# A change to a kernel

A Trainium2 kernel in Tile. Each change is traced through the code before it is run; then its result is given, and at the end why.

## The inputs

The reference program's inputs, by name, type and shape:

~~~text
x: float32 [3125, 64]
src: int32 [103125]
dst: int32 [103125]
edge_type_500: int32 [103125]
edge_type_8: int32 [103125]
edge_weight: float32 [103125]
L0_gnn_edge_W: float32 [3, 129, 64]
L0_gnn_edge_b: float32 [3, 64]
L0_gnn_node_W: float32 [3, 128, 64]
L0_gnn_node_b: float32 [3, 64]
L1_gnn_W_enc: float32 [64, 64]
L1_gnn_b_enc: float32 [64]
L1_gnn_W_rel: float32 [8, 64, 64]
L1_gnn_W_self: float32 [64, 64]
L1_gnn_bias: float32 [64]
L2_gnn_W1l: float32 [64, 64]
L2_gnn_b1: float32 [64]
L2_gnn_W1r: float32 [64, 64]
L2_gnn_W2l: float32 [64, 64]
L2_gnn_b2: float32 [64]
L2_gnn_W2r: float32 [64, 64]
L3_gnn_relation_embed: float32 [500, 64]
L3_gnn_ln_gamma: float32 [2, 64]
L3_gnn_ln_beta: float32 [2, 64]
L3_gnn_W_h: float32 [2, 64, 128]
L3_gnn_W_t: float32 [2, 64, 128]
L3_gnn_W_r: float32 [2, 64, 128]
L3_gnn_att_h: float32 [2, 2, 64]
L3_gnn_att_t: float32 [2, 2, 64]
L3_gnn_att_r: float32 [2, 2, 64]
L3_gnn_W_o: float32 [2, 128, 64]
~~~

## The kernel

This version passes the check below. Parts that the changes do not touch are left out, as marked.

~~~python
from contextlib import ExitStack
import concourse.bass as bass
import concourse.tile as tile
from concourse import mybir, bass_isa
from concourse.bass import ds
from concourse.masks import make_identity
dt = mybir.dt
F32, F16, BF, F8, I32, U8 = dt.float32, dt.float16, dt.bfloat16, dt.float8e4, dt.int32, dt.uint8
ALU = mybir.AluOpType
AF = mybir.ActivationFunctionType
AX = mybir.AxisListType
PSUM = bass.MemoryType.PSUM
DRAM = bass.MemoryType.DRAM
N = 3125
E = 103125
NB = 25
NP = NB * 128
ET = 806
EP = ET * 128
D = 64
def general(tc, io, out):
    nc = tc.nc
    with ExitStack() as ctx:
        cp = ctx.enter_context(tc.tile_pool(name="g_const", bufs=1))
        wp = ctx.enter_context(tc.tile_pool(name="g_work", bufs=1))
# ... lines 26 to 50 left out
        ewd = padded("ew", "edge_weight", F32, zeros[0:1, 0:EP - E])
# ... lines 52 to 161 left out
        wrel = wp.tile([64, 8, D], F32, name="g_wrel")
# ... lines 163 to 339 left out
        nc.sync.dma_start(out[3072:N, :], hn[0:53, 24, :])
WARM = 7
SCH = 198
NJ = 49
# ... lines 344 to 360 stand in the diff
    return mybir.DependencyInfo(mybir.DependencyClass.NoSync, mybir.DependencyReason.DATA)
class L0Pipe:
    GR = ((0, 7), (7, 6), (13, 7), (20, 6))
# ... lines 364 to 369 stand in the diff
        f, nc = self.f, self.f.nc
        t0, n = self.GR[g]
        pre = f.psP.tile([128, 7, 64], F32, name="tmp")
        nc.tensor.matmul(pre.rearrange("p a b -> p (a b)"), self.ew, f.m1[self.l][:, g * 7:g * 7 + 7, :].rearrange("p a f -> p (a f)"),
                         start=True, stop=False, skip_group_check=True)
        for q in range(n):
            tl = t0 + q
            i = tl if tl < 25 else self.j // 2
            oo = pre[:, q, :]
            s, d = self.ST[:, tl, :], self.DT[:, tl, :]
# ... lines 380 to 388 stand in the diff
        t0, n = self.GR[g]
# ... lines 390 to 395 stand in the diff
            self.first = False
class Fast:
    def __init__(self, tc, io, out, dbg=None, upto=99):
        self.tc, self.nc, self.io, self.out, self.dbg, self.upto = tc, tc.nc, io, out, dbg, upto
        self.gens = []
    def dma(self, o, i):
        return self.nc.sync.dma_start(o, i)
    def put(self, o, i):
        return self.nc.scalar.dma_start(o, i)
    def flag_ge(self, dst, src_max, lim):
        t = self.small.tile([128, 1], F32, name="fl")
# ... lines 407 to 415 stand in the diff
        with tc.tile_pool(name="f_flag", bufs=1) as fpool:
            self.flags = fpool.tile([128, 16], F32, name="flags")
            self.nc.vector.memset(self.flags, 0.0)
# ... lines 419 to 421 left out
    def main(self):
        tc = self.tc
        with ExitStack() as ctx:
            self.octx = ctx
            self.bctx = ctx.enter_context(ExitStack())
            self.cp = ctx.enter_context(tc.tile_pool(name="f_const", bufs=1))
            self.dp = ctx.enter_context(tc.tile_pool(name="f_dram", bufs=1, space=DRAM))
# ... lines 429 to 433 left out
    def fallback(self, force=False):
        tc, nc = self.tc, self.nc
        with tc.tile_pool(name="fb", bufs=1) as fp:
# ... lines 437 to 446 left out
    def consts(self):
# ... lines 448 to 462 left out
        self.id16 = cp.tile([128, 128], F16, name="id16")
        nc.vector.tensor_copy(self.id16, self.ident)
        self.lse = cp.tile([128, NB, 4], F32, name="lse_sb")
# ... lines 466 to 469 left out
    def phase_a(self):
        tc, nc, io, dp = self.tc, self.nc, self.io, self.dp
        self.ewd = dp.tile([128, NJ, 128], F16, name="ewd")
        self.ohd = dp.tile([3, NJ, 128, RB], F8, name="ohd")
# ... lines 474 to 480 left out
        with ExitStack() as ctx:
            ap = self.ap = ctx.enter_context(tc.tile_pool(name="a_keep", bufs=1))
            self.P = [ap.tile([128, NB, D], F16, name=f"P{k}") for k in range(2)]
            self.Pn = [ap.tile([128, NB, D], F16, name=f"Pn{k}") for k in range(2)]
            self.Q = ap.tile([128, NJ, D], F16, name="Qa")
# ... lines 486 to 488 left out
            for t in self.yb:
                nc.gpsimd.memset(t, 0.0)
# ... lines 491 to 496 stand in the diff
                tmp = c2.enter_context(tc.tile_pool(name="a_tmp", bufs=5, space=PSUM))
                self.psR = c2.enter_context(tc.tile_pool(name="a_psR", bufs=2, space=PSUM))
# ... lines 499 to 501 left out
                sk = c2.enter_context(tc.tile_pool(name="s_keep", bufs=1))
                self.recf = sk.tile([128, 7, 812], F16, name="recf")
                self.ij = sk.tile([128, 2, 812], F16, name="iV")
                self.jk = sk.tile([128, 812], F16, name="jk")
                self.av = sk.tile([128, 812], F16, name="av")
# ... lines 507 to 512 stand in the diff
                self.skd = [sk.tile([128, 128], F16, name=f"SD{k}") for k in range(3)]
                self.sk = [sk.tile([128, 128], F16, name=f"SK{k}") for k in range(3)]
                self.tt = [sk.tile([128, 4, 128], F16, name=f"TT{k}") for k in range(2)]
                self.scanp = c2.enter_context(tc.tile_pool(name="s_scan", bufs=2))
                self.ring = c2.enter_context(tc.tile_pool(name="s_ring", bufs=RINGB))
                self.wq = c2.enter_context(tc.tile_pool(name="s_wq", bufs=2))
                with ExitStack() as c3:
                    self.prologue(c3)
                self.shadow()
# ... lines 522 to 528 stand in the diff
                nc.gpsimd.memset(self.zst, 0.0)
# ... lines 530 to 538 stand in the diff
                    self.psA = c2.enter_context(tc.tile_pool(name="r_psA", bufs=2, space=PSUM))
                    self.l0_rest()
    def prologue(self, ctx):
        tc, nc, io = self.tc, self.nc, self.io
        pp = ctx.enter_context(tc.tile_pool(name="p_tmp", bufs=1))
# ... lines 544 to 550 left out
        x0 = pp.tile([128, NB, D], F32, name="x0p")
# ... lines 552 to 579 left out
        for k, key in enumerate(("L0_gnn_edge_b", "L0_gnn_node_b")):
# ... lines 581 to 607 left out
        nc.vector.tensor_scalar(id64, self.id16, 64.0, None, op0=ALU.mult)
# ... lines 609 to 612 left out
        bt = [pp.tile([128, 896], I32, name=f"bt{k}") for k in range(2)]
# ... lines 614 to 616 left out
        nc.vector.tensor_scalar(bt[0], sB, 7, None, op0=ALU.arith_shift_right)
# ... lines 618 to 684 left out
        self.hist = m[:, 2:4]
# ... lines 686 to 691 stand in the diff
        rowid = pp.tile([128, 2], F32, name="rowid")
        nc.vector.tensor_scalar(rowid[:, 1:2], self.pid[:, 2:3], 12.5, None, op0=ALU.is_gt)
# ... lines 694 to 699 left out
        nc.scalar.activation(bad, bad, AF.Relu, accum_out=m[:, 1:2])
        nc.scalar.activation(ewB, ewB, AF.Square, accum_out=m[:, 4:5])
# ... lines 702 to 754 left out
        th = pp.tile([128, 4, 256], F32, name="rth")
# ... lines 756 to 783 left out
        sq = pp.tile([128, 128], F32, name="secsq")
        hi = pp.tile([128, 128], F16, name="sechi")
        lo = pp.tile([128, 128], F32, name="seclo")
# ... lines 787 to 789 left out
        nc.vector.tensor_tensor(sq[q], c, c, op=ALU.mult)
        nc.vector.tensor_copy(hi[q], sq[q])
        nc.vector.tensor_tensor(lo[q], sq[q], hi[q], op=ALU.subtract)
# ... lines 793 to 796 left out
        nc.vector.tensor_tensor(c, sq[q], lo[q], op=ALU.add)
# ... lines 798 to 815 left out
        self.one1 = self.cp.tile([128, 4], F32, name="one1")
# ... lines 817 to 819 left out
        nc, sp = self.nc, self.scanp
# ... lines 821 to 848 left out
    def rank_to(self, nseg):
        nc, sp = self.nc, self.scanp
        nseg = min(nseg, len(self.scan_segs))
        self.scan_to(nseg)
        while self.rank_done < nseg:
            self.rank_done += 1
            if self.rank_done == 1:
                continue
            k0, n, c0, c1, mk = self.scan_q.pop(0)
            nch = c1 - c0
            pr = self.psT.tile([128, 8, 4], F32, name="tmp")
            for q in range(n):
                nc.tensor.matmul(pr[:, q, :], mk[:, q * 128:(q + 1) * 128], self.sel, start=True, stop=True)
            rv = pr[:, 0:n, c0:c1].rearrange("p k c -> p c k")
            def cols(t):
                o = c0 * SCH + k0
# ... lines 865 to 880 stand in the diff
        self.dma(wf, self.io["L0_gnn_edge_W"][l, 128:129, :].to_broadcast([128, D]))
        self.flag_ge(self.flags[:, 4:5], self.absmax(wf), 100.0)
        wh = self.small.tile([128, D], F16, name="wh")
        nc.vector.tensor_copy(wh, wf)
        nc.vector.tensor_tensor(wh[64:128, :], wf[64:128, :], wh[64:128, :], op=ALU.subtract)
        nc.gpsimd.tensor_tensor(self.m1[l], self.msk.unsqueeze(2).to_broadcast([128, 28, D]), wh.unsqueeze(1).to_broadcast([128, 28, D]), op=ALU.mult)
    def pq_tables(self, l, ys, b, P, Q):
# ... lines 888 to 892 left out
        for q, j in enumerate(js):
            for hh in range(2):
                self.lin(p[hh * 64:hh * 64 + 64, 1 + q, :], ys[:, q * 64:q * 64 + 64], w["wd"])
        nc.scalar.copy(P[0][:, b, :], p[:, 0, :])
        nc.vector.tensor_tensor(P[1][:, b, :], p[:, 0, :], P[0][:, b, :], op=ALU.subtract)
# ... lines 898 to 906 stand in the diff
        for _ in range(n):
            keep = []
            for g in self.gens:
                if next(g, True) is None:
# ... lines 911 to 978 left out
    def a1(self, j):
# ... lines 980 to 982 left out
        T = self.tt[j % 2]
# ... lines 984 to 1005 left out
    def a2(self, j):
# ... lines 1007 to 1010 left out
        g(T[:, 1, 0:96].rearrange("p (a b) -> p a b", b=32)[:, :, 0:TJ], rj[:, 0:1, :].to_broadcast([128, 3, TJ]))
# ... lines 1012 to 1014 left out
        p = self.psT.tile([128, 4, 128], F32, name="tmp")
# ... lines 1016 to 1023 stand in the diff
        nc.scalar.copy(ew, p[:, 2, :])
# ... lines 1025 to 1034 stand in the diff
    def a3(self, j, part):
        nc = self.nc
        B, rj = self.B[j], self.rj[j]
        if part == 0:
            oh3 = self.wp.tile([128, 3, TJ, 128], F8, name="oh3")
            dec = self.wp.tile([128, DEC], F8, name="dec")
            self.oh[j] = dict(oh3=oh3, ST=oh3[:, 0], DT=oh3[:, 1], SE=oh3[:, 2], dec=dec,
                              DE=dec[:, 0:TJ * 64].rearrange("p (a b) -> p a b", b=64), C=dec[:, TJ * 64:].rearrange("p (a b) -> p a b", b=64))
        o = self.oh[j]
        if part in (0, 1):
            main = o["ST" if part == 0 else "DT"]
            nc.vector.tensor_scalar(main.rearrange("p a b -> p (a b)"), B[part], self.pid1[:, part:part + 1], None, op0=ALU.is_equal, saturate=False)
        elif part == 2:
            TB = self.wp.tile([128, TJ, 128], F16, name="TB", bufs=1)
            o["TB"] = TB
            nc.vector.tensor_scalar(TB.rearrange("p a b -> p (a b)"), B[2], self.pid1[:, 0:1], None, op0=ALU.is_equal)
    def de_part(self, j, k):
        nc = self.nc
        o = self.oh[j]
        t0, n = L0Pipe.GR[k]
        p = self.psT.tile([128, 7, 64], F32, name="tmp")
        nc.tensor.matmul(p[:, 0:n, :].rearrange("p a b -> p (a b)"), self.skd[j % 3], self.secd[:, t0:t0 + n, :].rearrange("p a b -> p (a b)"), start=True, stop=True)
        nc.scalar.activation(o["DE"][:, t0:t0 + n, :], p[:, 0:n, :], AF.Relu, bias=self.one1[:, 0:1], saturate=False)
# ... lines 1058 to 1076 left out
        SE, DE = o["SE"], o["DE"]
# ... lines 1078 to 1117 left out
    def shadow(self):
        tc, nc = self.tc, self.nc
        with ExitStack() as ctx:
# ... lines 1121 to 1137 left out
            def bit(j, k, n=5):
# ... lines 1139 to 1147 left out
                self.rank_to(q + RAHEAD)
                self.m_to(m)
                self.mm_to(m - 1)
            aggs, pend = None, None
            for j in range(2):
# ... lines 1153 to 1162 stand in the diff
                o = self.oh[s]
                pipe = L0Pipe(self, 0, s, o["ST"], o["DT"], o["DE"], self.ew.pop(s), self.P, self.Q)
                pipe.pre(0)
# ... lines 1166 to 1212 left out
                for tl in range(TJ):
                    mm = nc.tensor.matmul(agg[:, 64:128], self.ones8, o["DE"][:, tl, :], start=False, stop=(tl == TJ - 1), skip_group_check=True)
                    if tl == 0:
                        tc.add_manual_dep(mm.ins, pipe.lead.ins.name, nosync(), reason="one start per bank")
# ... lines 1217 to 1219 left out
                if s == 0:
                    self.pq_check(self.P, self.Q)
# ... lines 1222 to 1227 stand in the diff
                self.stores(s)
                del self.rj[s], self.B[s]
# ... lines 1230 to 1235 stand in the diff
                if "xTn" in self.dbg:
                    for b in range(NB):
                        t = self.wq.tile([128, 128], F16, name="rowt")
                        self.dma(t, self.xTd[1][b])
                        t2 = self.wq.tile([128, 128], F32, name="dbgt")
# ... lines 1241 to 1246 left out
    def stream(self, pool, j, names, de=False):
        r = []
        for k in names:
            t = pool.tile([128, TJ, 128], F8, name="m" + k)
            self.dma(t.rearrange("p a b -> p (a b)"), self.ohd[("ST", "DT", "SE").index(k), j])
            r.append(t)
        if de:
            t = pool.tile([128, TJ, 64], F8, name="mDE")
            self.dma(t.rearrange("p a b -> p (a b)"), self.ded[j, :, 0:TJ * 64])
            r.append(t)
        return r
# ... lines 1258 to 1260 left out
    def ln_steps(self, pool, t, dst):
        nc = self.nc
        nb = t.shape[1]
        st = pool.tile([128, 4, 4], F32, name="lnst", bufs=4)
        cx = pool.tile([128, 4, D], F32, name="lncx", bufs=3)[:, 0:nb]
        sq = pool.tile([128, 4, D], F32, name="lnsq", bufs=3)[:, 0:nb]
# ... lines 1267 to 1278 left out
    def l0_rest(self):
        tc, nc = self.tc, self.nc
        with ExitStack() as ctx:
            sp = ctx.enter_context(tc.tile_pool(name="r_s", bufs=4))
            self.mp = ctx.enter_context(tc.tile_pool(name="r_m", bufs=4))
# ... lines 1284 to 1286 left out
            self.build_m1(1)
            st = {}
# ... lines 1289 to 1304 stand in the diff
            def agg(l, j, g):
                pipe = st[(l, j)]
                pipe.agg(g)
                if g == 0 and st.get("pend") is not None:
                    b, aggs, pl = st["pend"]
# ... lines 1310 to 1316 left out
                if j % 2 == 0:
                    st["aggs"] = wp.tile([128, 128], F32, name="aggs")
# ... lines 1319 to 1352 left out
    def lin(self, o, sT, w, bias=None, start=True, stop=True):
# ... lines 1354 to 1363 left out
    def b_setup(self):
        nc, io, dp = self.nc, self.io, self.dp
        self.bp = bp = self.bctx.enter_context(self.tc.tile_pool(name="b_keep", bufs=1, side="right"))
        self.xh = bp.tile([128, NB, D], F32, name="xh")
        self.tab = [bp.tile([128, NB, 128], F16, name=f"tab{k}") for k in range(2)]
        self.sT = [bp.tile([128, NB, 128], F16, name=f"sT{k}") for k in range(2)]
        self.tmx = bp.tile([128, 24], F32, name="tmx")
        nc.vector.memset(self.tmx, 0.0)
        self.wenc = self.stack2(bp, "wenc", io["L1_gnn_W_enc"], D)
# ... lines 1373 to 1381 stand in the diff
        nc = self.nc
        b0, nb = 4 * g, (4 if g < 6 else 1)
        bs = slice(b0, b0 + nb)
        x = self.x0[:, bs, :]
        yield from self.ln_steps(self.nwp, x, x)
# ... lines 1387 to 1416 left out
    def phase_b(self):
        tc, nc, io = self.tc, self.nc, self.io
        with ExitStack() as ctx:
            bp = ctx.enter_context(tc.tile_pool(name="b_w", bufs=1))
            psT = ctx.enter_context(tc.tile_pool(name="b_psT", bufs=2, space=PSUM))
            psH = ctx.enter_context(tc.tile_pool(name="b_psH", bufs=2, space=PSUM))
            psG = ctx.enter_context(tc.tile_pool(name="b_psG", bufs=4, space=PSUM))
# ... lines 1424 to 1453 left out
    def l1(self, ctx, psT, psG, psH):
        tc, nc, io = self.tc, self.nc, self.io
        sp = ctx.enter_context(tc.tile_pool(name="l1_s", bufs=3))
        wp = ctx.enter_context(tc.tile_pool(name="l1_w", bufs=2))
        op = ctx.enter_context(tc.tile_pool(name="l1_oh", bufs=8))
        tab, xh, x2 = self.tab[0], self.xh, self.x2
        bt = [dict(j=j, g0=g0, n=min(4, TJ - g0)) for j in range(NJ) for g0 in range(0, TJ, 4)]
        cur = {}
        def gather(b):
# ... lines 1463 to 1469 left out
            ST = cur["ST"]
            G = psG.tile([128, 4, 128], F32, name="G")
            for k in range(b["n"]):
                tl = b["g0"] + k
# ... lines 1474 to 1477 left out
            for k in range(b["n"]):
                tl = b["g0"] + k
# ... lines 1480 to 1482 left out
        def conv(b):
# ... lines 1484 to 1486 left out
        def hmm(b):
            j = b["j"]
            if b["g0"] == 0:
                cur["H"] = psH.tile([128, 512], F32, name="H")
            H = cur["H"]
            for k in range(b["n"]):
                tl = b["g0"] + k
                nc.tensor.matmul(H, b["Gs"][:, k, :], b["oh"][k], start=(tl == 0), stop=(tl == TJ - 1))
# ... lines 1495 to 1503 stand in the diff
                return
            bb = j // 2
# ... lines 1506 to 1519 stand in the diff
            self.adv()
        self.drain()
    def load_C(self, l, c):
        nj = 8 if c < 6 else 1
        C = self.cp2.tile([128, 8, NB * 64], F8, name="C")
        self.dma(C[:, 0:nj, :], self.ded[c * 8:c * 8 + nj, :, TJ * 64:].rearrange("j p c -> p j c"))
        self.Cs[(l, c)] = C
    def l2(self, psT, psG, psH):
        tc, nc, io = self.tc, self.nc, self.io
        x2 = self.x2
        def main(l, c):
            nj = 8 if c < 6 else 1
            C = self.Cs.pop((l, c))
            a = psG.tile([128, 512], F32, name="G")
# ... lines 1534 to 1541 left out
        def post(l, c, ag):
            wl, wr, bias = self.w2[l]
# ... lines 1544 to 1568 left out
            if l == 0:
                self.drain()
# ... lines 1571 to 1586 stand in the diff
            for q in range(7):
                r.append((7 * q, 7 * q + 7, 4 * ig, 4, ig * 196 + q * 28, [(j, 4 * ig + k) for j in range(7 * q, 7 * q + 7) for k in range(4)]))
            r.append((8 * ig, 8 * ig + 8, 25, 1, 1225 + ig * 8, [(j, j // 2) for j in range(8 * ig, 8 * ig + 8)]))
# ... lines 1590 to 1594 left out
    def load_piece(self, pool, name, tb, piece):
        j0, j1, t0, nt, _, tiles = piece
        t = pool.tile([128, 28, 128], F8, name=name)
        n = len(tiles)
        self.dma(t[:, 0:n, :].rearrange("p (j k) c -> p j (k c)", k=nt), self.ohd[tb, j0:j1, :, t0 * 128:(t0 + nt) * 128].rearrange("j p c -> p j c"))
# ... lines 1600 to 1606 stand in the diff
        nc, io, wp = self.nc, self.io, self.nwp
        wf = wp.tile([128, 2, 128], F32, name="whtf")
# ... lines 1609 to 1617 left out
        self.dma(gb[:, 0, :], io["L3_gnn_ln_gamma"][l:l + 1, :].to_broadcast([128, D]))
        self.dma(gb[:, 1, :], io["L3_gnn_ln_beta"][l:l + 1, :].to_broadcast([128, D]))
        self.dma(wo, io["L3_gnn_W_o"][l])
# ... lines 1621 to 1627 stand in the diff
        nc, wp = self.nc, self.nwp
        w2, att, gb, wo = self.nw
        b0, nb = 4 * g, (4 if g < 6 else 1)
        h = wp.tile([128, 4, D], F32, name="hg", bufs=3)[:, 0:nb]
        yield from self.ln_steps(wp, cur[:, b0:b0 + nb, :], h)
# ... lines 1633 to 1647 left out
        th = wp.tile([128, 2, 512], F32, name="th")
# ... lines 1649 to 1659 left out
    def node_scores(self, l):
        nc, wp, scn = self.nc, self.nwp, self.scn
        se = wp.tile([128, NB, 2], F32, name="se")
        ct = wp.tile([128, 2, 2], F32, name="ct")
        nc.scalar.activation(se, scn[:, :, 2:4], AF.Exp)
# ... lines 1665 to 1687 stand in the diff
            for o, t in ((v[0:64, :, q, :], hi), (v[64:128, :, q, :], lo)):
                self.nc.vector.tensor_copy(o, t[q * 64:q * 64 + 64])
    def batches(self, nb):
        r = []
        for ig in range(7):
            ps = self.pieces(ig)
            for k, p in enumerate(ps):
                n = len(p[5])
                st = nb if n % 7 else 7
# ... lines 1697 to 1701 left out
    def iteration(self, l, it, cur, ent):
        nc, wp, gp, sp = self.nc, self.cwp, self.cgp, self.csp
# ... lines 1704 to 1707 left out
        zin = self.zst if it == 0 else self.zt[(it - 1) % 2]
        zout = self.zt[it % 2]
        ex, rz = self.ex, self.rz
        bt = self.batches(4 if it == 0 else 8)
        def gather(b):
            if b["g0"] == 0:
                b["T"] = [self.load_piece(sp, "c" + k, i, b["p"]) if it == 0 or i else None for i, k in enumerate(("ST", "DT", "SE"))]
                self.curT = b["T"]
            b["T"] = self.curT
            ST, DT, SE = b["T"]
            tl = b["p"][5][b["g0"]:b["g0"] + b["n"]]
# ... lines 1719 to 1727 stand in the diff
                G = self.psG.tile([128, 8, 128], F32, name="G")
                for k, (j, i) in enumerate(tl):
                    nc.tensor.matmul(G[:, k, :], DT[:, b["g0"] + k, :], zin[:, j, 0:128], start=True, stop=True)
            b["G"] = G
# ... lines 1732 to 1762 stand in the diff
            b["hi"] = hi.rearrange("p (n x) -> p n x", n=n)
            b["lo"] = lot[:, 0:n * 2 * w].rearrange("p (n x) -> p n x", n=n)
        def scatter(b):
            if b["first"]:
                self.acc = self.psA.tile([128, 4, 256] if it == 0 else [128, 4, 128], F32, name="acc")
# ... lines 1768 to 1770 left out
            ig, SE = b["ig"], b["T"][2]
            for k, (j, i) in enumerate(b["tl"]):
                a = self.acc[:, i - 4 * ig, 0:2 * w]
                nc.tensor.matmul(a, SE[:, b["g0"] + k, :], b["hi"][:, k, :], start=False, stop=False, skip_group_check=True)
                nc.tensor.matmul(a, SE[:, b["g0"] + k, :], b["lo"][:, k, :], start=False, stop=False, skip_group_check=True)
            b["acc"] = self.acc
        def finish(b):
            if not b["last"]:
                return
            ig, acc = b["ig"], b["acc"]
            ni = 4 if ig < 6 else 1
            i0 = 4 * ig
# ... lines 1783 to 1796 left out
            nc.vector.tensor_tensor(zf[:, 0:ni], av[:, :, :, 0:64], rz[:, i0:i0 + ni, :].unsqueeze(3).to_broadcast([128, ni, 2, 64]), op=ALU.mult)
            eng = nc.gpsimd if ig < 5 else nc.vector
            eng.tensor_tensor(zf[:, 0:ni], zf[:, 0:ni], self.h15[:, i0:i0 + ni, :].unsqueeze(2).to_broadcast([128, ni, 2, 64]), op=ALU.add)
# ... lines 1800 to 1809 stand in the diff
            b0, nb = 4 * ig, (4 if ig < 6 else 1)
            yield
            yield
            t = self.psG.tile([128, 4, 128], F32, name="G")
# ... lines 1814 to 1819 left out
            u = self.psG.tile([128, 4, D], F32, name="G")
# ... lines 1821 to 1834 left out
        st = ((0, gather), (LAG0[0], scores), (LAG0[1], product), (LAG0[2], low), (LAG0[3], scatter), (LAG0[4], finish)) if it == 0 else ((0, gather), (LAG1[0], product), (LAG1[1], low), (LAG1[2], scatter), (LAG1[3], finish))
# ... lines 1836 to 1841 left out
    def phase_c(self, ctx):
        tc, nc, io = self.tc, self.nc, self.io
        kp = self.ckp = ctx.enter_context(tc.tile_pool(name="c_k", bufs=1))
        wp = self.cwp = ctx.enter_context(tc.tile_pool(name="c_w", bufs=2))
        self.csp = ctx.enter_context(tc.tile_pool(name="c_s", bufs=3))
        self.cgp = ctx.enter_context(tc.tile_pool(name="c_g", bufs=4))
# ... lines 1848 to 1850 left out
        self.ex = kp.tile([128, 1274, 2], F32, name="ex")
# ... lines 1852 to 1858 left out
        cur = x3
# ... lines 1860 to 1885 left out
    arrays, io = {}, {}
# ... lines 1887 to 1889 left out
        io[name] = nc.dram_tensor(f"in_{name}_dram", a.shape, _mybir.dt.from_np(a.dtype), kind="ExternalInput").ap()
# ... lines 1891 to 1898 left out
~~~

## The check

Each version is built for the chip and then run in the instruction-level simulator with its race detector on. The run must end, and the outputs must be finite and agree with the reference within bounds. A version can fail by a data race, a semaphore race, a deadlock, NaN or inf, wrong values, a read of memory that it has not written, or a refusal by the build. The simulator fills memory that was never written with NaN and refuses most reads of bytes that still belong to an earlier tile. Tile gives a tile its slot at its first write; tiles of one tag take their slots in the order in which the code first writes them, while other ready work may be reordered; a deadlock over slots is found when the kernel is built. The race detector takes semaphore waits and drains, with what follows from them, as order. Queue order serves between TensorE's matmuls and transposes, except in the row-tile case below; on another engine it does not order a compute instruction's write after an earlier compute instruction's read, whatever the distance. It also counts as data races, when nothing orders them, two engines on one PSUM bank and 32-partition quadrant, reads included; two matmuls from different row tiles of one tiling mode into one bank and quadrant; and two Pool instructions in which different Q7 cores both read or both write the same 16 partitions, the cores being counted from each operand's start partition. A wait on an engine's compute instruction covers its earlier compute instructions. Most reads of SBUF or PSUM bytes last written under another tensor's name are refused, padding included.

## Change 1, to the kernel above

~~~diff
--- before.py
+++ after.py
@@ -344,17 +344,21 @@
 TJ = 26
 RB = 3328
 DEC = (TJ + NB) * 64
-LAG0 = (1, 2, 4, 5, 7)
-LAG1 = (1, 3, 5, 7)
-NA0 = (3,) * 6
-M0 = (4,) * 6
-NA1 = (2,) * 6
-M1 = (4,) * 6
-AHEAD = 3
+LAG0 = (1, 2, 5, 6, 8)
+LAG1 = (1, 3, 6, 8)
+NA0 = (6,) * 6
+M0 = (8,) * 6
+NA1 = (5,5,6)*2
+M1 = (8,8,7)*2
+AHEAD = 4
 JA, JB, JSH = 3972, 30720, 16
 RINGB = 6
 SCANB = 4
 RAHEAD = 1
+FINL = 5
+SKA = 10
+SPLIT = ()
+SPLIT0 = 9
 def j0_of(t):
     return max(0, (JA * t - JB) >> JSH)
 def nosync():
@@ -364,6 +368,7 @@
     def __init__(self, f, l, j, ST, DT, DE, ew, P, Q):
         self.f, self.l, self.j, self.ST, self.DT, self.DE, self.ew, self.P, self.Q = f, l, j, ST, DT, DE, ew, P, Q
         self.m = {}
+        self.split = SPLIT if l == 0 and j >= SPLIT0 else ()
         self.a = f.psA.tile([128, 128], F32, name="agg")
         self.first = True
     def pre(self, g):
@@ -380,9 +385,17 @@
             nc.tensor.matmul(oo, s, self.P[0][:, i, :], start=False, stop=False, skip_group_check=True)
             nc.tensor.matmul(oo, s, self.P[1][:, i, :], start=False, stop=False, skip_group_check=True)
             nc.tensor.matmul(oo, d, self.Q[:, self.j, :], start=False, stop=True, skip_group_check=True)
+        if g in self.split:
+            m32 = f.mp.tile([128, 7, 64], F32, name="m32", bufs=2)
+            lo = f.mp.tile([128, 7, 64], F16, name="mlo", bufs=2)
+            nc.scalar.activation(m32[:, 0:n, :], pre[:, 0:n, :], AF.Relu)
+            hi = m32.rearrange("p a b -> p (a b)").bitcast(BF)[:, 1::2].rearrange("p (a b) -> p a b", b=64)
+            nc.gpsimd.tensor_tensor(lo[:, 0:n, :], m32[:, 0:n, :], hi[:, 0:n, :], op=ALU.subtract)
+            self.m[g] = (hi, lo)
+            return
         m = f.mp.tile([128, 7, 128], F16, name="mhl")
         nc.scalar.activation(m[:, 0:n, 0:64], pre[:, 0:n, :], AF.Relu)
-        nc.vector.scalar_tensor_tensor(m[:, 0:n, 64:128], pre[:, 0:n, :], 0.0, m[:, 0:n, 0:64], op0=ALU.max, op1=ALU.subtract)
+        f.mark = nc.vector.scalar_tensor_tensor(m[:, 0:n, 64:128], pre[:, 0:n, :], 0.0, m[:, 0:n, 0:64], op0=ALU.max, op1=ALU.subtract)
         self.m[g] = m
     def agg(self, g):
         nc = self.f.nc
@@ -390,6 +403,10 @@
         m = self.m.pop(g)
         for q in range(n):
             tl = t0 + q
+            if g in self.split:
+                for k in range(2):
+                    nc.tensor.matmul(self.a[k * 64:k * 64 + 64, 0:64], m[k][:, q, :], self.DE[:, tl, :], start=False, stop=(tl == TJ - 1), skip_group_check=True)
+                continue
             mm = nc.tensor.matmul(self.a[:, 0:64], m[:, q, :], self.DE[:, tl, :], start=self.first, stop=(tl == TJ - 1), skip_group_check=True)
             if self.first:
                 self.lead = mm
@@ -407,9 +424,13 @@
         self.nc.vector.tensor_scalar(t, src_max, lim, None, op0=ALU.is_lt)
         self.nc.vector.tensor_scalar(t, t, -1.0, 1.0, op0=ALU.mult, op1=ALU.add)
         self.nc.vector.tensor_tensor(dst, dst, t, op=ALU.max)
-    def absmax(self, ap):
+    def behind(self, x, mark):
+        if mark is not None:
+            self.tc.add_manual_dep(x.ins, mark.ins.name, nosync(), reason="not before its data can be there")
+    def absmax(self, ap, mark=None):
         t = self.small.tile([128, 1], F32, name="am")
-        self.nc.vector.tensor_reduce(t, ap, {2: AX.X, 3: AX.XY, 4: AX.XYZ}[len(ap.shape)], ALU.max, apply_absolute_value=True)
+        r = self.nc.vector.tensor_reduce(t, ap, {2: AX.X, 3: AX.XY, 4: AX.XYZ}[len(ap.shape)], ALU.max, apply_absolute_value=True)
+        self.behind(r, mark)
         return t
     def run(self):
         tc = self.tc
@@ -491,6 +512,7 @@
             self.xTd = [dp.tile([NB, 128, 128], F16, name=f"xTd{k}") for k in range(3)]
             self.m1 = [ap.tile([128, 28, D], F16, name=f"m1{l}") if l == 0 else None for l in range(3)]
             self.msk = ap.tile([128, 28], F16, name="msk")
+            self.st0 = (ap.tile([128, TJ, 128], F8, name="st0"), ap.tile([128, TJ, 128], F8, name="dt0"), ap.tile([128, 128], F16, name="ew0"))
             kp = self.octx.enter_context(tc.tile_pool(name="f_keep", bufs=1, side="right"))
             self.rkall = kp.tile([128, NJ, TJ], F32, name="rkall")
             with ExitStack() as c2:
@@ -507,6 +529,7 @@
                 self.key = sk.tile([128, 812], F32, name="key")
                 self.bk = sk.tile([128, 812], F16, name="bk")
                 self.flr = sk.tile([128, 812], F16, name="flr")
+                self.rall = sk.tile([128, 812], F16, name="rall")
                 self.rtab = [sk.tile([128, 16], F16, name=f"rtab{k}") for k in range(2)]
                 self.sec = sk.tile([128, TJ, 128], F16, name="sec")
                 self.secd = sk.tile([128, TJ, 64], F16, name="secd")
@@ -522,7 +545,7 @@
             if self.upto >= 2:
                 xp = self.octx.enter_context(tc.tile_pool(name="f_x", bufs=1, side="right"))
                 self.x0 = xp.tile([128, NB, D], F32, name="x0")
-                self.srall = xp.tile([128, 1274, 4], F32, name="srall")
+                self.srall = xp.tile([128, 1274, 2, 4], F16, name="srall")
                 self.h15 = xp.tile([128, NB, D], F32, name="h15")
                 self.scn = xp.tile([128, NB, 4], F32, name="scn")
                 self.zst = xp.tile([128, 50, 70], F16, name="zst")
@@ -530,9 +553,6 @@
                 nc.gpsimd.memset(self.zst[0:64, :, 64], 1.0)
                 self.lnl = xp.tile([128, NB, 4], F32, name="lnl")
                 self.nwp = self.octx.enter_context(tc.tile_pool(name="n_w", bufs=2, side="right"))
-                nc.gpsimd.memset(self.x0[:, 24, :], 0.0)
-                self.dma(self.x0[:, 0:24, :], io["x"][0:3072, :].rearrange("(b p) f -> p b f", p=128))
-                self.dma(self.x0[0:53, 24, :], io["x"][3072:N, :])
                 with ExitStack() as c2:
                     self.psT = c2.enter_context(tc.tile_pool(name="r_psT", bufs=2, space=PSUM))
                     self.psP = c2.enter_context(tc.tile_pool(name="r_psP", bufs=4, space=PSUM))
@@ -686,6 +706,7 @@
         self.hjunk = pp.tile([128, 896], F16, name="hjunk")
         for k in range(6):
             self.scan_to(k + 1)
+            self.rank_to(k)
             self.adv(2)
         self.drain()
         self.build_sec(pp)
@@ -865,16 +886,15 @@
                 if nch == 1:
                     return t[:, o:o + n].unsqueeze(1)
                 return t[:, 6:6 + 4 * SCH].rearrange("p (c k) -> p c k", c=4)[:, :, k0 - 6:k0 - 6 + n]
-            ov = sp.tile([128, 4, 8], F32, name="ov")[:, 0:nch, 0:n]
-            rb = sp.tile([128, 4, 8], F32, name="rb")[:, 0:nch, 0:n]
+            ov = sp.tile([128, 4, 8], F32, name="ov", bufs=4)[:, 0:nch, 0:n]
+            rb = cols(self.rall)
             nc.scalar.copy(rb, rv)
             nc.vector.tensor_scalar(ov, rb, 128.5, None, op0=ALU.is_gt)
             nc.gpsimd.tensor_tensor(cols(self.bk), ov, cols(self.av), op=ALU.mult)
             nc.gpsimd.tensor_tensor(cols(self.bk), cols(self.bk), cols(self.iV), op=ALU.add)
-            nc.vector.tensor_tensor(cols(self.flr), ov, cols(self.nd), op=ALU.mult)
-            nc.vector.scalar_tensor_tensor(cols(self.flr), rb, 256.5, cols(self.flr), op0=ALU.is_gt, op1=ALU.max)
-            nc.vector.scalar_tensor_tensor(ov, ov, -128.0, rb, op0=ALU.mult, op1=ALU.add)
-            nc.vector.tensor_tensor(cols(self.key), ov, cols(self.jk), op=ALU.add)
+            kt = sp.tile([128, 4, 8], F32, name="kt")[:, 0:nch, 0:n]
+            nc.vector.scalar_tensor_tensor(kt, ov, -128.0, rb, op0=ALU.mult, op1=ALU.add)
+            nc.vector.tensor_tensor(cols(self.key), kt, cols(self.jk), op=ALU.add)
     def build_m1(self, l):
         nc = self.nc
         wf = self.small.tile([128, D], F32, name="wf")
@@ -898,9 +918,9 @@
         n = len(js)
         nc.scalar.copy(Q[:, js[0]:js[0] + n, :], p[:, 1:1 + n, :])
         nc.vector.tensor_tensor(Q[64:128, js[0]:js[0] + n, :], p[64:128, 1:1 + n, :], Q[64:128, js[0]:js[0] + n, :], op=ALU.subtract)
-    def pq_check(self, P, Q):
-        self.flag_ge(self.flags[:, 6:7], self.absmax(P[0]), 10000.0)
-        self.flag_ge(self.flags[:, 6:7], self.absmax(Q), 10000.0)
+    def pq_check(self, P, Q, mark=None):
+        self.flag_ge(self.flags[:, 6:7], self.absmax(P[0], mark), 10000.0)
+        self.flag_ge(self.flags[:, 6:7], self.absmax(Q, mark), 10000.0)
     def go(self, g):
         self.gens.append(g)
     def adv(self, n=1):
@@ -1016,8 +1036,6 @@
         for k in (3, 1, 2):
             nc.tensor.matmul(p[:, k, :], T[:, k, :], self.id16, start=True, stop=True)
         SK, SD = self.sk[j % 3], self.skd[j % 3]
-        x16 = self.wq.tile([96, 128], F16, name="x16", bufs=1)
-        nc.scalar.activation(x16, p[0:96, 1, :], AF.Identity, bias=self.one1[0:96, 1:2])
         nc.scalar.activation(SD[0:26, :], p[0:26, 3, :], AF.Identity, bias=self.one1[0:26, 2:3])
         nc.scalar.activation(SD[32:58, :], p[32:58, 3, :], AF.Square, bias=self.one1[32:58, 2:3])
         ew = self.wq.tile([128, 128], F16, name="ew", bufs=4)
@@ -1025,10 +1043,17 @@
         self.dma(self.ewd[:, j, :], ew)
         self.ew[j] = ew
         g = nc.gpsimd
+        sq = self.wq.tile([90, 128], F32, name="sq", bufs=1)
+        sh = self.wq.tile([90, 128], F16, name="sqh", bufs=1)
+        if j < SKA:
+            for o, r, fn in ((SK, slice(0, 26), AF.Identity), (SK, slice(32, 58), AF.Square), (sq, slice(64, 90), AF.Square), (sh, slice(64, 90), AF.Square)):
+                nc.scalar.activation(o[r], p[r, 1, :], fn, bias=self.one1[r, 1:2])
+            g.tensor_tensor(SK[64:90, :], sq[64:90, :], sh[64:90, :], op=ALU.subtract)
+            return
+        x16 = self.wq.tile([96, 128], F16, name="x16", bufs=1)
+        nc.scalar.activation(x16, p[0:96, 1, :], AF.Identity, bias=self.one1[0:96, 1:2])
         g.tensor_copy(SK[0:26, :], x16[0:26, :])
         g.tensor_tensor(SK[32:58, :], x16[32:58, :], x16[32:58, :], op=ALU.mult)
-        sq = self.wq.tile([90, 128], F32, name="sq", bufs=1)
-        sh = self.wq.tile([90, 128], F16, name="sqh", bufs=1)
         g.tensor_tensor(sq[64:90, :], x16[64:90, :], x16[64:90, :], op=ALU.mult)
         g.tensor_copy(sh[64:90, :], sq[64:90, :])
         g.tensor_tensor(SK[64:90, :], sq[64:90, :], sh[64:90, :], op=ALU.subtract)
@@ -1153,10 +1178,11 @@
                 prep(j)
                 self.a1(j)
                 self.a2(j)
-            for part in range(3):
-                self.a3(0, part)
-            for k in range(4):
-                self.de_part(0, k)
+                if j == 0:
+                    for part in range(3):
+                        self.a3(0, part)
+                    for k in range(4):
+                        self.de_part(0, k)
             prep(2)
             for s in range(NJ):
                 nx, n2 = s + 1 < NJ, s + 2 < NJ
@@ -1222,6 +1248,10 @@
                 if s % 8 == 0:
                     self.dg = self.wp.tile([1, 512], F32, name="dg")
                 nc.scalar.copy(self.dg[:, (s % 8) * 64:(s % 8) * 64 + 64], agg[0:1, 64:128])
+                if s == NJ - 4:
+                    for k in range(2):
+                        self.dma(self.st0[k].rearrange("p a b -> p (a b)"), self.ohd[k, 0])
+                    self.dma(self.st0[2], self.ewd[:, 0, :])
                 if s % 2 == 1 or s == NJ - 1:
                     self.xload(0, s // 2)
                     pend = (s // 2, aggs)
@@ -1230,6 +1260,9 @@
             self.go(self.node_update(0, pend[0], pend[1], self.Pn))
             self.drain()
             m = self.wp.tile([128, 1], F32, name="mflr")
+            t, ra = self.jk[:, 0:ET], self.rall[:, 0:ET]
+            nc.vector.scalar_tensor_tensor(t, ra, 128.5, self.nd[:, 0:ET], op0=ALU.is_gt, op1=ALU.mult)
+            nc.vector.scalar_tensor_tensor(self.flr[:, 0:ET], ra, 256.5, t, op0=ALU.is_gt, op1=ALU.max)
             nc.vector.tensor_reduce(m, self.flr[:, 0:ET], AX.X, ALU.max)
             nc.vector.tensor_copy(self.flags[:, 0:1], m)
             if self.dbg:
@@ -1289,16 +1322,24 @@
             def pre(l, j, g):
                 P = (self.P, self.Pn)[l % 2]
                 if g == 0:
-                    ST, DT, DE = self.stream(sp, j, ("ST", "DT"), de=True)
-                    ew = sp.tile([128, 128], F16, name="ew")
-                    self.dma(ew, self.ewd[:, j, :])
+                    if (l, j) == (1, 0):
+                        ST, DT, ew = self.st0
+                        (DE,) = self.stream(sp, j, (), de=True)
+                    else:
+                        ST, DT, DE = self.stream(sp, j, ("ST", "DT"), de=True)
+                        ew = sp.tile([128, 128], F16, name="ew")
+                        self.dma(ew, self.ewd[:, j, :])
                     if j % 2 == 1 or j == NJ - 1:
                         self.xload(l, j // 2)
                     st[(l, j)] = L0Pipe(self, l, j, ST, DT, DE, ew, P, self.Q)
                 st[(l, j)].pre(g)
                 if g == 3:
                     if j == 1:
-                        self.pq_check(P, self.Q)
+                        self.pq_check(P, self.Q, self.mark)
+                    if j == 6 and l == 1:
+                        nc.gpsimd.memset(self.x0[:, 24, :], 0.0)
+                        self.dma(self.x0[:, 0:24, :], self.io["x"][0:3072, :].rearrange("(b p) f -> p b f", p=128))
+                        self.dma(self.x0[0:53, 24, :], self.io["x"][3072:N, :])
                     if j == 20 and l == 1:
                         self.build_m1(2)
                         self.b_setup()
@@ -1373,9 +1414,12 @@
         self.benc = self.bias16(bp, "benc", io["L1_gnn_b_enc"])
         self.wself = self.stack2(bp, "wself", io["L1_gnn_W_self"], D)
         self.bself = self.bias16(bp, "bself", io["L1_gnn_bias"])
-        self.wrel = bp.tile([128, 8, D], F32, name="wrel")
+        wf = self.mp.tile([128, 8, D], F32, name="wrelf", bufs=1)
         for h in range(2):
-            self.dma(self.wrel[h * 64:h * 64 + 64], io["L1_gnn_W_rel"].rearrange("r d o -> d r o"))
+            self.dma(wf[h * 64:h * 64 + 64], io["L1_gnn_W_rel"].rearrange("r d o -> d r o"))
+        self.wrel = bp.tile([128, 2, 8, D], F16, name="wrel")
+        self.behind(nc.scalar.copy(self.wrel[:, 0], wf), self.mark)
+        nc.vector.tensor_tensor(self.wrel[:, 1], wf, self.wrel[:, 0], op=ALU.subtract)
     def tab_max(self, k, g, t):
         self.nc.vector.tensor_reduce(self.tmx[:, 8 * k + g:8 * k + g + 1], t, AX.XY, ALU.max, apply_absolute_value=True)
     def l1_group(self, g, ps):
@@ -1495,9 +1539,12 @@
             if b["g0"] + b["n"] < TJ:
                 return
             if j % 2 == 0:
-                cur["Hs"] = wp.tile([128, 8, 128], F32, name="Hs")
-            b["Hs"] = cur["Hs"]
-            self.mark = nc.scalar.copy(b["Hs"][:, :, (j % 2) * 64:(j % 2) * 64 + 64], H.rearrange("p (r t) -> p r t", r=8))
+                cur["Hs"] = wp.tile([128, 8, 128], F32, name="Hs"), self.nwp.tile([128, 8, 128], F16, name="th")
+            b["Hs"] = Hs, Hl = cur["Hs"]
+            c = slice((j % 2) * 64, (j % 2) * 64 + 64)
+            self.mark = nc.scalar.copy(Hs[:, :, c], H.rearrange("p (r t) -> p r t", r=8))
+            hi = Hs.rearrange("p r t -> p (r t)").bitcast(BF)[:, 1::2].rearrange("p (r t) -> p r t", r=8)
+            nc.gpsimd.tensor_tensor(Hl[:, :, c], Hs[:, :, c], hi[:, :, c], op=ALU.subtract)
         def fin(b):
             j = b["j"]
             if b["g0"] + b["n"] < TJ or not (j % 2 or j == NJ - 1):
@@ -1506,14 +1553,18 @@
             n = 128 if bb < 24 else 64
             u = psT.tile([128, 64], F32, name="tmp")
             self.lin(u[0:n, :], self.sT[0][:, bb, 0:n], self.wself, self.bself, stop=False)
+            Hs, Hl = b["Hs"]
+            hi = Hs.rearrange("p r t -> p (r t)").bitcast(BF)[:, 1::2]
             for r in range(8):
-                nc.tensor.matmul(u[0:n, :], b["Hs"][:, r, 0:n], self.wrel[:, r, :], start=False, stop=(r == 7))
+                for v, h in ((0, hi[:, r * 128:r * 128 + n]), (1, Hl[:, r, 0:n])):
+                    for q in range(2):
+                        nc.tensor.matmul(u[0:n, :], h, self.wrel[:, q, r, :], start=False, stop=(r == 7 and v == 1 and q == 1))
             nc.vector.scalar_tensor_tensor(x2[0:n, bb, :], u[0:n, :], 0.0, xh[0:n, bb, :], op0=ALU.max, op1=ALU.add)
             if bb % 4 == 3 or bb == 24:
                 g = bb // 4
                 self.go(self.l2_group(g, 0, x2[:, 4 * g:bb + 1, :], psT))
-        st = ((0, gather), (1, conv), (2, hmm), (4, fin))
-        for s in range(len(bt) + 4):
+        st = ((0, gather), (1, conv), (2, hmm), (FINL, fin))
+        for s in range(len(bt) + FINL):
             for d, f in st:
                 if 0 <= s - d < len(bt):
                     f(bt[s - d])
@@ -1571,16 +1622,22 @@
         self.drain()
         self.node_scores(0)
         self.flag_ge(self.flags[:, 7:8], self.absmax(self.tmx), 60000.0)
+        self.flag_ge(self.flags[:, 7:8], self.absmax(self.tmx[:, 0:8]), 1000.0)
     def load_sr(self, q):
         nc = self.nc
         t = self.nwp.tile([128, 7, TJ, 4], F32, name="srt", bufs=1)
         js = slice(7 * q, 7 * q + 7)
         self.dma(t.rearrange("p j t v -> p j (t v)"), self.srd[:, js, :])
+        def split(p0, n, v):
+            hi, lo = (self.srall[:, p0:p0 + n, x, :] for x in range(2))
+            if len(v.shape) == 4:
+                hi, lo = (x.rearrange("p (j k) v -> p j k v", k=4) for x in (hi, lo))
+            nc.gpsimd.tensor_copy(hi, v)
+            nc.gpsimd.tensor_tensor(lo, v, hi, op=ALU.subtract)
         for ig in range(6):
-            p0 = ig * 196 + q * 28
-            nc.gpsimd.tensor_copy(self.srall[:, p0:p0 + 28, :].rearrange("p (j k) v -> p j k v", k=4), t[:, :, 4 * ig:4 * ig + 4, :])
+            split(ig * 196 + q * 28, 28, t[:, :, 4 * ig:4 * ig + 4, :])
         for k, p0 in ((24, 1176), (25, 1225)):
-            nc.gpsimd.tensor_copy(self.srall[:, p0 + 7 * q:p0 + 7 * q + 7, :], t[:, :, k, :])
+            split(p0 + 7 * q, 7, t[:, :, k, :])
     def pieces(self, ig):
         r = []
         if ig < 6:
@@ -1600,7 +1657,7 @@
         return t
     def node_lnl(self):
         nc, lnl = self.nc, self.lnl
-        nc.vector.tensor_scalar(lnl, self.lse, 1e-18, None, op0=ALU.max)
+        self.behind(nc.vector.tensor_scalar(lnl, self.lse, 1e-18, None, op0=ALU.max), self.mark)
         nc.scalar.activation(lnl, lnl, AF.Ln)
         nc.vector.tensor_scalar(lnl, lnl, self.rmax[:, 0:1], None, op0=ALU.subtract)
     def node_weights(self, l):
@@ -1621,7 +1678,7 @@
         w2 = wp.tile([128, 2, 256], F16, name="wht2")
         f = wf.rearrange("p q n -> p (q n)")
         cast = nc.scalar.copy(w2[:, 0, :], f)
-        self.tc.add_manual_dep(cast.ins, self.mark.ins.name, nosync(), reason="not before its data can be there")
+        self.behind(cast, self.mark)
         nc.vector.tensor_tensor(w2[:, 1, :], f, w2[:, 0, :], op=ALU.subtract)
         self.nw = (w2, att, gb, wo)
     def node_group(self, l, g, cur, ps, nm="G"):
@@ -1665,23 +1722,26 @@
         nc.vector.tensor_reduce(ct[:, 0, :], se.rearrange("p b h -> p h b"), AX.X, ALU.add)
         nc.gpsimd.partition_all_reduce(ct[:, 1, :], ct[:, 0, :], 128, bass_isa.ReduceOp.add)
         nc.scalar.activation(ct[:, 0, :], ct[:, 1, :], AF.Ln, scale=1.0 / NP)
-        sh = wp.tile([128, NB, 2], F16, name="sth")
-        sl = wp.tile([128, NB, 2], F16, name="stl")
-        nc.scalar.copy(sh, scn[:, :, 2:4])
-        nc.vector.tensor_tensor(sl, scn[:, :, 2:4], sh, op=ALU.subtract)
-        self.zmove(self.zst, sh, sl, 0, NB, 65, 67)
+        sh = wp.tile([128, NB, 2, 2], F16, name="sth")
+        sl = wp.tile([128, NB, 2, 2], F16, name="stl")
+        st = scn[:, :, 2:4].unsqueeze(2).to_broadcast([128, NB, 2, 2])
+        nc.scalar.copy(sh, st)
+        nc.vector.tensor_tensor(sl, st, sh, op=ALU.subtract)
+        self.zmove(self.zst, sh.rearrange("p b a h -> p b (a h)"), sl.rearrange("p b a h -> p b (a h)"), 0, NB, 65, 69)
+        bd = wp.tile([128, NB, 2], F32, name="bd")
+        nc.vector.tensor_tensor(bd, scn[:, :, 0:2], self.lnl[:, :, 2 * l:2 * l + 2], op=ALU.add)
+        nc.vector.tensor_tensor(bd, bd, ct[:, 0:1, :].to_broadcast([128, NB, 2]), op=ALU.add)
+        nc.vector.scalar_tensor_tensor(bd, bd, 0.01, bd, op0=ALU.mult, op1=ALU.max)
+        nc.vector.tensor_scalar(bd, bd, -2.7725887, None, op0=ALU.add)
         su = wp.tile([128, NB, 4], F32, name="su")
-        nc.vector.tensor_copy(su[:, :, 0:2], scn[:, :, 0:2])
-        nc.vector.tensor_tensor(su[:, :, 2:4], scn[:, :, 0:2], self.lnl[:, :, 2 * l:2 * l + 2], op=ALU.add)
-        nc.vector.tensor_tensor(su[:, :, 2:4], su[:, :, 2:4], ct[:, 0:1, :].to_broadcast([128, NB, 2]), op=ALU.add)
-        nc.vector.scalar_tensor_tensor(su[:, :, 2:4], su[:, :, 2:4], 0.01, su[:, :, 2:4], op0=ALU.mult, op1=ALU.max)
-        nc.vector.tensor_scalar(su[:, :, 2:4], su[:, :, 2:4], -2.7725887, None, op0=ALU.add)
+        nc.vector.tensor_tensor(su[:, :, 0:2], scn[:, :, 0:2], bd, op=ALU.subtract)
+        nc.vector.scalar_tensor_tensor(su[:, :, 2:4], bd, -100.0, scn[:, :, 0:2], op0=ALU.mult, op1=ALU.add)
         shub = wp.tile([128, NB, 2, 4], F16, name="shub")
         nc.scalar.copy(shub[:, :, 0, :], su)
         nc.vector.tensor_tensor(shub[:, :, 1, :], su, shub[:, :, 0, :], op=ALU.subtract)
         self.shub = shub
         self.flag_ge(self.flags[:, 8:9], self.absmax(self.nw[2]), 100.0)
-        self.flag_ge(self.flags[:, 9:10], self.absmax(scn), 20000.0)
+        self.flag_ge(self.flags[:, 9:10], self.absmax(scn), 200.0)
     def zmove(self, z, hi, lo, b0, nb, c0, c1):
         v = z[:, 2 * b0:2 * (b0 + nb), c0:c1].rearrange("p (b q) c -> p b q c", q=2)
         for q in range(2):
@@ -1719,9 +1779,13 @@
             b["tl"] = tl
             if it == 0:
                 G = self.psG.tile([128, 7, 72], F32, name="G")
+                p0, m = b["p"][4] + b["g0"], b["n"]
+                for v in range(2):
+                    nc.tensor.matmul(G[:, 0:m, 65:69].rearrange("p k (a h) -> p k a h", a=2), self.id16,
+                                     self.srall[:, p0:p0 + m, v, 2 * l:2 * l + 2].unsqueeze(2).to_broadcast([128, m, 2, 2]), start=(v == 0), stop=False, skip_group_check=True)
                 for k, (j, i) in enumerate(tl):
                     q = b["g0"] + k
-                    nc.tensor.matmul(G[:, k, 0:69], DT[:, q, :], zin[:, j, 0:69], start=True, stop=False, skip_group_check=True)
+                    nc.tensor.matmul(G[:, k, 0:69], DT[:, q, :], zin[:, j, 0:69], start=False, stop=False, skip_group_check=True)
                     for v in range(2):
                         nc.tensor.matmul(G[:, k, 65:69], ST[:, q, :], self.shub[:, i, v, :], start=False, stop=(v == 1), skip_group_check=True)
             else:
@@ -1732,31 +1796,35 @@
         def scores(b):
             G, n, (j0, j1, t0, nt, pos, _), g0 = b["G"], b["n"], b["p"], b["g0"]
             t = wp.tile([128, 7, 2], F32, name="tt", bufs=4)
-            nc.vector.tensor_tensor(t[:, 0:n], G[:, 0:n, 65:67], self.srall[:, pos + g0:pos + g0 + n, 2 * l:2 * l + 2], op=ALU.add)
-            nc.vector.scalar_tensor_tensor(t[:, 0:n], t[:, 0:n], 0.01, t[:, 0:n], op0=ALU.mult, op1=ALU.max)
-            nc.vector.tensor_tensor(t[:, 0:n], t[:, 0:n], G[:, 0:n, 67:69], op=ALU.subtract)
+            nc.vector.tensor_scalar(t[:, 0:n], G[:, 0:n, 67:69], 0.01, None, op0=ALU.mult)
+            nc.vector.tensor_tensor(t[:, 0:n], t[:, 0:n], G[:, 0:n, 65:67], op=ALU.max)
             nc.scalar.activation(ex[:, pos + g0:pos + g0 + n, :], t[:, 0:n], AF.Exp)
         def product(b):
             G, n, pos = b["G"], b["n"], b["p"][4] + b["g0"]
-            prt = gp.tile([128, 8 * 128], F32, name="pr", bufs=6)
+            prt = gp.tile([128, 8 * 128], F32, name="pr", bufs=7)
             pr = prt[:, 0:n * 2 * w].rearrange("p (n h w) -> p n h w", h=2, w=w)
-            nd = n - (n * 3 // 7 if n < 7 else (NA1 if it else NA0)[b['k'] % 6])
-            e = ex[:, pos:pos + nd, :].unsqueeze(3).to_broadcast([128, nd, 2, w])
+            u = 2 * n
+            ua = (u * (6 if it == 0 else 5) + 7) // 14 if n < 7 else (NA1 if it else NA0)[b['k'] % 6]
             if it == 0:
-                gi = G[:, 0:nd, 0:65].unsqueeze(2).to_broadcast([128, nd, 2, w])
+                ua -= ua % 2
+            ud = u - ua
+            if it == 0:
+                nd = ud // 2
+                nc.vector.tensor_tensor(pr[:, 0:nd], G[:, 0:nd, 0:65].unsqueeze(2).to_broadcast([128, nd, 2, w]),
+                                        ex[:, pos:pos + nd, :].unsqueeze(3).to_broadcast([128, nd, 2, w]), op=ALU.mult)
             else:
-                gi = G[:, 0:nd, :].rearrange("p k (h d) -> p k h d", h=2)
-            nc.vector.tensor_tensor(pr[:, 0:nd], gi, e, op=ALU.mult)
-            for k in range(nd, n):
-                for hh in range(2):
-                    g = G[:, k, 0:65] if it == 0 else G[:, k, hh * 64:hh * 64 + 64]
-                    self.mark = nc.scalar.activation(pr[:, k, hh, :], g, AF.Copy, scale=ex[:, pos + k, hh:hh + 1])
+                e = ex.rearrange("p t h -> p (t h)")[:, 2 * pos:2 * pos + ud].unsqueeze(2).to_broadcast([128, ud, w])
+                nc.vector.tensor_tensor(prt[:, 0:ud * w].rearrange("p (u w) -> p u w", w=w), G[:, 0:n, :].rearrange("p k (h d) -> p (k h) d", h=2)[:, 0:ud], e, op=ALU.mult)
+            for v in range(ud, u):
+                k, hh = v // 2, v % 2
+                g = G[:, k, 0:65] if it == 0 else G[:, k, hh * 64:hh * 64 + 64]
+                self.mark = nc.scalar.activation(pr[:, k, hh, :], g, AF.Copy, scale=ex[:, pos + k, hh:hh + 1])
             b["pr"] = prt
         def low(b):
             n, prt = b["n"], b["pr"]
             lot = gp.tile([128, 8 * 128], F16, name="lo")
             hi = prt.bitcast(BF)[:, 1:n * 4 * w:2]
-            m = ((n * 4 + 6) // 7 if n < 7 else (M1 if it else M0)[b['k'] % 6]) * 2 * w
+            m = ((2 * n * 8 + 13) // 14 if n < 7 else (M1 if it else M0)[b['k'] % 6]) * w
             nc.gpsimd.tensor_tensor(lot[:, 0:m], prt[:, 0:m], hi[:, 0:m], op=ALU.subtract)
             if m < n * 2 * w:
                 nc.vector.tensor_tensor(lot[:, m:n * 2 * w], prt[:, m:n * 2 * w], hi[:, m:], op=ALU.subtract)
@@ -1800,10 +1868,12 @@
             zff = zf.rearrange("p k h d -> p k (h d)")
             if it < 2:
                 hi = wp.tile([128, 4, 128], F16, name="zhi")[:, 0:ni]
-                lo = wp.tile([128, 4, 128], F16, name="zlo")[:, 0:ni]
                 nc.scalar.copy(hi, zff[:, 0:ni])
-                nc.vector.tensor_tensor(lo, zff[:, 0:ni], hi, op=ALU.subtract)
-                self.zmove(zout, hi, lo, i0, ni, 0, 128)
+                v = zout[:, 2 * i0:2 * (i0 + ni), :].rearrange("p (b q) c -> p b q c", q=2)
+                for q in range(2):
+                    r = slice(q * 64, q * 64 + 64)
+                    nc.vector.tensor_tensor(v[64:128, :, q, :], zff[r, 0:ni], hi[r], op=ALU.subtract)
+                    nc.scalar.copy(v[0:64, :, q, :], hi[r])
                 return
             self.go(tail(ig, zff))
         def tail(ig, zff):
~~~

### Trace

**Step 1: hunks in order.**
- Constants: `LAG0`, `LAG1`, `NA0/M0/NA1/M1` now in half-tiles, `AHEAD` 3 to 4, `FINL=5`, `SKA=10`, `SPLIT=()`.
- `L0Pipe`: `self.split`, tiles `m32`/`mlo`, `f.mark`.
- `behind`, `absmax(ap, mark)`, `pq_check(..., mark)`.
- `st0` (3328+3328+256 B), `rall` (1624 B).
- `srall` becomes F16 `[128,1274,2,4]`; the x0 load moves into `pre`.
- Prologue: `rank_to(k)`. `rank_to`: `ov` bufs 4, `rb` in `rall`, new `kt`, `flr` deferred to the end of `shadow`.
- `a2`: ScalarE writes `SK` for j<10. `shadow`: `a3(0)` and `de_part(0)` move into j=0; `st0` loads at s=45.
- `l0_rest`: `st0` used at (1,0).
- `b_setup`: `wrel` F16 pair. `l1`: `Hl` under tag "th", 32 matmuls in `fin`.
- `load_sr`, `node_lnl`, `node_weights`, `node_scores`, `gather`, `scores`, `product`, `low`, `finish`.

**Step 2: split path.** `self.split = SPLIT if ... else ()` gives `()` in both cases. `g in self.split` is never true, so `m32`, `mlo` and the 64-column matmuls are never built. That leaves only `f.mark` here.

**Step 3: marks.** Does `self.mark` exist wherever it is read? `pq_check` at j=1, g=3 follows `st[(l, j)].pre(g)`, which sets it. `b_setup` at j=20 and the later `node_lnl` follow too. Each edge runs from a newer instruction to an older one, so these edges alone form no cycle. Some edges join ScalarE and VectorE with NoSync; they carry no data, since real dependencies are tracked separately. In `shadow`, `pq_check(self.P, self.Q)` passes None.

**Step 4: ranks.** Does `rank_to(k)` find its entries? `scan_to(k+1)` runs first, and k calls pop at most k-1 entries. Whether `sel`, `av`, `jk` and `nd` are filled by then is in left-out lines. `rb` in F16 holds integer counts exactly to 2048, and larger ones stay above 256.5. `kt = ov*-128 + rb` replaces the in-place form.

The late `flr` reads `rall[:, 0:ET]`, columns 0..805. `cols` names 6..797 in the four-chunk form, and single-chunk segments reach 0..5 and 798..805 (3*198+204=798). The old code wrote `flr` through the same `cols`. Whether segment 0 is ranked elsewhere is not printed. `jk` serves as scratch only after its last `key` use.

**Step 5: `a2`.** For j<10, `SK[0:26]`, `SK[32:58]`, `sq[64:90]` and `sh[64:90]` come from `p[r,1,:]` with `one1[r,1:2]`. Starts are 0, 32 and 64. The old path read the same bias over rows 0:96. `sq-sh` gives the same low part when the values are integers. The Pool subtraction reads and writes rows 64..89, which one set of cores owns. It closes.

**Step 6: `shadow` order.** `a3(0, part)` needs `B[0]` and `rj[0]`; `prep(0)` and `a1(0)` precede it. `de_part(0,k)` reads `skd[0]`, written by `a2(0)`, and writes `o["DE"]`, created in part 0. Nothing from j=1 is used.

**Step 7: `st0`.** At s=45 the DMA reads `ohd[k,0]`, 3328 bytes per partition, equal to 26*128. `stores(0)` wrote it at s=0, and Tile tracks the DRAM tile. `ST, DT, ew = self.st0` matches the constructor. `stream(sp, j, (), de=True)` returns one element, which `(DE,)` unpacks. Layer 2 streams as usual.

**Step 8: `AHEAD`=4.** In `l0_rest`, `mhl` has four slots. If `pre(s)` is emitted before `agg(s-4)`, the write waits for matmuls that do not depend on it, so there is a delay and no cycle. The harder question is the layer boundary: `pre(l+1,0,3)` reads P blocks 20..24, and block 24 is written after `agg(l,48,3)`. If S is the next layer's first step, that `pre` comes at S+3. If `agg` comes first, or the layers are drained, the read is new; otherwise it is stale. The loop is left out, so this stays open.

**Step 9: x0.** The load at l=1, j=6 precedes the j=20 `b_setup`, whose groups read `self.x0[:, bs, :]`. Memset of block 24 precedes its 53-row DMA. Printed readers all come later.

**Step 10: `l1`.** `Hs` even half goes to columns 0:64, odd to 64:128. For j=48, n=64 and only written columns are read. `Hl` is 2048 B under "th", smaller than the 4096 B `th` of `node_group`. The BF16 high half, stride 2 and offset 2 bytes, is element-aligned. 8*2*2 matmuls end with `stop` at r=7, v=1, q=1, after `lin(..., stop=False)`. `wf` comes from `self.mp`, which is open in `l0_rest`. A pair lives from lag 2 to lag 5, and pairs are 14 batches apart, so two slots do.

**Step 11: score algebra.** Columns 65:67 hold x-bd and 67:69 hold x-100bd, where x includes edge, source and target scores. `max(0.01*(x-100bd), x-bd)` equals leaky(x)-bd, as before. `zst` now gets target scores in 65:69, inside width 70. The identity matmul has free dims m, 2 (step 0), 2 into a tile of 7*72*4=2016 B, one bank. `start=(v == 0)` clears the bank's bits; the next DT matmul overwrites 0:65 and adds in 65:69, as the Trainium skill's PSUM page describes for clear and set bits. The 200 flag marks inputs whose `scn` part could bring the 100bd term near the F16 limit; it does not cover the `lnl` part.

**Step 12: `load_sr`.** 28 positions reshape to 7x4, matching the `t` slice; columns 24 and 25 use 7 positions. Size stays 20384 B.

**Step 13: `product`/`low`.** it=0, n=7: u=14, ua=6, nd=4. n=4: ua=3 goes to 2, nd=3. n=1: ua=0. it>0, n=8: ua=5, ud=11; ScalarE does v=11..15, starting at k=5, hh=1. The low split is at 8 of 16, and `hi` has n*2*w elements. Each element has one writer. ScalarE and VectorE share a bank of G, which Tile serializes.

**Step 14: lags.** it>0: `pr` lives from lag 1 to 6, six tiles against seven slots; `lo` from 3 to 6, four against four. A piece load may wait on scatter s-6, which depends on nothing newer. Finish still trails scatter by two.

**Step 15: `finish`.** VectorE inputs `zff[r]` and `hi[r]` share a start quadrant; outputs fill 64:128 and 0:64 for each q, covering all of `v`. It closes.

**Step 16: weighing.** Space grows by about 9 KB in phase A, with no total to form. The open places are the layer boundary (F), `rall` coverage (G) and space (H). None is shown failing. The riskiest new access is the 65:69 accumulation, closed by `start=(v == 0)` followed by `start=False`. The forecast is a pass.

Verdict before the run: it passes the check (chance of passing: 68 in 100).

### Result

The version passed the check.

## Why change 1 passed

A near version produced NaN or inf:

~~~text
NonfiniteError: lo_47072 has 34 nonfinite elements, 0.2043269230769231%
~~~

From that version to this one:

~~~diff
--- before.py
+++ after.py
@@ -1742,5 +1742,5 @@
         self.shub = shub
         self.flag_ge(self.flags[:, 8:9], self.absmax(self.nw[2]), 100.0)
-        self.flag_ge(self.flags[:, 9:10], self.absmax(scn), 20000.0)
+        self.flag_ge(self.flags[:, 9:10], self.absmax(scn), 200.0)
     def zmove(self, z, hi, lo, b0, nb, c0, c1):
         v = z[:, 2 * b0:2 * (b0 + nb), c0:c1].rearrange("p (b q) c -> p b q c", q=2)
@@ -1780,13 +1780,13 @@
             if it == 0:
                 G = self.psG.tile([128, 7, 72], F32, name="G")
+                p0, m = b["p"][4] + b["g0"], b["n"]
+                for v in range(2):
+                    nc.tensor.matmul(G[:, 0:m, 65:69].rearrange("p k (a h) -> p k a h", a=2), self.id16,
+                                     self.srall[:, p0:p0 + m, v, 2 * l:2 * l + 2].unsqueeze(2).to_broadcast([128, m, 2, 2]), start=(v == 0), stop=False, skip_group_check=True)
                 for k, (j, i) in enumerate(tl):
                     q = b["g0"] + k
-                    nc.tensor.matmul(G[:, k, 0:69], DT[:, q, :], zin[:, j, 0:69], start=True, stop=False, skip_group_check=True)
+                    nc.tensor.matmul(G[:, k, 0:69], DT[:, q, :], zin[:, j, 0:69], start=False, stop=False, skip_group_check=True)
                     for v in range(2):
-                        nc.tensor.matmul(G[:, k, 65:69], ST[:, q, :], self.shub[:, i, v, :], start=False, stop=False, skip_group_check=True)
-                p0 = b["p"][4] + b["g0"]
-                m = b["n"]
-                for v in range(2):
-                    nc.tensor.matmul(G[:, 0:m, 65:69].rearrange("p k (a h) -> p k a h", a=2), self.id16, self.srall[:, p0:p0 + m, v, 2 * l:2 * l + 2].unsqueeze(2).to_broadcast([128, m, 2, 2]), start=False, stop=(v == 1), skip_group_check=True)
+                        nc.tensor.matmul(G[:, k, 65:69], ST[:, q, :], self.shub[:, i, v, :], start=False, stop=(v == 1), skip_group_check=True)
             else:
                 G = self.psG.tile([128, 8, 128], F32, name="G")
~~~

All tiles of an it == 0 batch share one bank: `G = self.psG.tile([128, 7, 72], F32, name="G")` is 2016 B. By the Trainium skill's PSUM page, a start clears the written bits of the whole 2 KiB bank in the quadrants written, and a later matmul overwrites where the bit is clear. Here only the first edge-score matmul has `start=(v == 0)`. It covers 65:69 of every tile. The DT matmul then has `start=False`, so it overwrites 0:65 and adds in 65:69, and ST adds `shub`.

The near version put `start=True` on each tile's DT matmul and the edge scores last. After the loop only the last tile's bits stood, so in the others `srall` replaced the target and source scores and the `bd` shift. `ex` was then an exponential without its shift.

The message names a `lo` tile. Likely the residual of a large product passed the F16 range in `lot`. An infinite `ex` would spoil all 65 columns of a head, and 34 is no multiple of 65.

34 at 0.2043% is 16640 elements, 128 x 130. That fits the one tile of `lo` that each matmul in `scatter` reads, in a batch of any size. The message does not settle how the bad values arose. The near diff also moves the `scn` flag from 20000.0 to 200.0.

On a chip. No chip run of this version is shown, and a pass in the simulator leaves that open.

The trace in hindsight. The forecast was right, and step 11 decided it: it placed the single `start=(v == 0)` before the DT matmuls and named clear and set bits, though it did not try the other order.

Step 10 is false in "A pair lives from lag 2 to lag 5". The first write is at the even j's last batch and the read is in the odd j's `fin`, 7 + 3 = 10 batches later. That is still under 14.

Step 13's "The low split is at 8 of 16" holds for two of three batches of n=8; `M1` gives 7 in the third. Its "ua=5, ud=11" has the same limit: `NA1` gives 6 in the third, so `ud` is 10 there and ScalarE starts at v=10. Each element still has one writer.

Steps 4, 8 and 16 left open the rank coverage, the layer boundary and the space. They rested on left-out lines. The pass settles them for the simulator.

To carry over. When matmuls that fill several column ranges of one PSUM bank are reordered, list every start in that bank in order and check that no range still to be added to had its bits cleared by a later start.
